# Attention walk rescheduled: probability transposes and value products issued in pairs, with scores, chunks, output projections and the last turn's tail placed anew

A Trainium2 kernel in raw Bass, reviewed for correctness before it was run.

## The reference

~~~python
import numpy as np
import jax
import jax.numpy as jnp
def _softmax(x, axis=-1):
    return jax.nn.softmax(x, axis=axis)
def _gelu(x):
    return jax.nn.gelu(x, approximate=True)
def _silu(x):
    return jax.nn.silu(x)
def _sigmoid(x):
    return jax.nn.sigmoid(x)
def _layernorm(x, axis=-1, eps=1e-05):
    m = jnp.mean(x, axis=axis, keepdims=True)
    v = jnp.var(x, axis=axis, keepdims=True)
    return (x - m) / jnp.sqrt(v + eps)
def _scatter_add(tgt, idx, src, axis=0):
    return tgt.at[idx].add(src)
def _segment_sum(src, seg, n):
    return jax.ops.segment_sum(src, seg, n)
kernel_name = 'mk_adaln_d1_jaxref_r8_d33931'
def setup_inputs(seed: int=0):
    np.random.seed(seed)
    _w = jnp.asarray
    def _L0_attn_setup():
        import jax, jax.numpy as jnp
        import numpy as np
        B, S, HID = (1, 512, 256)
        NH, NKV, D = (16, 4, 128)
        QPG = NH // NKV
        GROUP = (QPG + 2) * D
        TOTAL = NKV * GROUP
        key = jax.random.key(seed)
        k0, k1, k2 = jax.random.split(key, 3)
        x = jax.random.normal(k0, (B, S, HID), dtype=jnp.float32)
        weight_qkv = jax.random.normal(k1, (TOTAL, HID), dtype=jnp.float32) * 0.02
        weight_proj = jax.random.normal(k2, (HID, NH * D), dtype=jnp.float32) * 0.02
        return {'x': x, 'weight_qkv': weight_qkv, 'weight_proj': weight_proj}
    _L0_attn_in = _L0_attn_setup()
    def _L0_ffn_setup():
        import jax, jax.numpy as jnp
        import numpy as np
        HIDDEN = 256
        INTER = 1024
        SCALE = 64.0
        def fwht(x):
            orig_shape = x.shape
            n = orig_shape[-1]
            x = x.reshape(-1, n)
            h = 1
            while h < n:
                x = x.reshape(-1, n // (2 * h), 2, h)
                a, b = (x[:, :, 0, :], x[:, :, 1, :])
                x = jnp.stack([a + b, a - b], axis=2).reshape(-1, n)
                h *= 2
            return (x / jnp.sqrt(jnp.asarray(n, x.dtype))).reshape(orig_shape)
        key = jax.random.key(seed)
        ks = jax.random.split(key, 8)
        inp = jax.random.normal(ks[0], (4, 256, HIDDEN), dtype=jnp.float32)
        SU_ug = jnp.where(jax.random.bernoulli(ks[1], 0.5, (HIDDEN,)), 1.0, -1.0).astype(jnp.float32)
        SU_dp = jnp.where(jax.random.bernoulli(ks[2], 0.5, (INTER,)), 1.0, -1.0).astype(jnp.float32)
        Wscale_ug = jax.random.uniform(ks[3], (2 * INTER,), jnp.float32, 0.5, 1.5)
        Wscale_dp = jax.random.uniform(ks[4], (HIDDEN,), jnp.float32, 0.5, 1.5)
        W_up = jax.random.normal(ks[5], (INTER, HIDDEN), dtype=jnp.float32) * 0.02
        W_gate = jax.random.normal(ks[6], (INTER, HIDDEN), dtype=jnp.float32) * 0.02
        W_down = jax.random.normal(ks[7], (HIDDEN, INTER), dtype=jnp.float32) * 0.02
        return {'input': inp, 'SU_ug': SU_ug, 'SU_dp': SU_dp, 'Wscale_ug': Wscale_ug, 'Wscale_dp': Wscale_dp, 'W_up': W_up, 'W_gate': W_gate, 'W_down': W_down}
    _L0_ffn_in = _L0_ffn_setup()
    _L0_c = _w((lambda *s: np.random.randn(*s).astype(np.float32) * 0.05)(2, 256))
    _L0_wmod = _w((lambda *s: np.random.randn(*s).astype(np.float32) * 0.05)(256, 6 * 256) * 256 ** (-0.5))
    _d = {'L0_attn_x': _L0_attn_in['x'], 'L0_attn_weight_qkv': _L0_attn_in['weight_qkv'], 'L0_attn_weight_proj': _L0_attn_in['weight_proj'], 'L0_ffn_SU_ug': _L0_ffn_in['SU_ug'], 'L0_ffn_SU_dp': _L0_ffn_in['SU_dp'], 'L0_ffn_Wscale_ug': _L0_ffn_in['Wscale_ug'], 'L0_ffn_Wscale_dp': _L0_ffn_in['Wscale_dp'], 'L0_ffn_W_up': _L0_ffn_in['W_up'], 'L0_ffn_W_gate': _L0_ffn_in['W_gate'], 'L0_ffn_W_down': _L0_ffn_in['W_down'], 'L0_c': _L0_c, 'L0_wmod': _L0_wmod}
    _x0 = _d['L0_attn_x']
    _d['L0_attn_x'] = jax.random.normal(jax.random.fold_in(jax.random.key(seed), 1), (2, 1024, 256), dtype=_x0.dtype)
    del _x0
    return _d
def reference(L0_attn_x, L0_attn_weight_qkv, L0_attn_weight_proj, L0_ffn_SU_ug, L0_ffn_SU_dp, L0_ffn_Wscale_ug, L0_ffn_Wscale_dp, L0_ffn_W_up, L0_ffn_W_gate, L0_ffn_W_down, L0_c, L0_wmod):
    def _L0_attn_ref(x, weight_qkv, weight_proj):
        import jax, jax.numpy as jnp
        import numpy as np
        B, S, HID = (1, 512, 256)
        NH, NKV, D = (16, 4, 128)
        QPG = NH // NKV
        GROUP = (QPG + 2) * D
        TOTAL = NKV * GROUP
        b, s, _ = x.shape
        qkv = jnp.einsum('bsh,ph->bsp', x, weight_qkv).reshape(b, s, NKV, GROUP)
        q = qkv[..., :QPG * D].reshape(b, s, NKV, QPG, D)
        k = qkv[..., QPG * D:(QPG + 1) * D]
        v = qkv[..., (QPG + 1) * D:]
        scale = 1.0 / jnp.sqrt(jnp.float32(D))
        scores = jnp.einsum('bsgqd,btgd->bgqst', q, k) * scale
        causal = jnp.tril(jnp.ones((s, s), dtype=bool))
        scores = jnp.where(causal, scores, jnp.finfo(scores.dtype).min)
        attn = jax.nn.softmax(scores, axis=-1)
        out = jnp.einsum('bgqst,btgd->bsgqd', attn, v)
        out = out.reshape(b, s, NH * D)
        return jnp.einsum('bse,he->bsh', out, weight_proj)
    def _L0_ffn_ref(input, SU_ug, SU_dp, Wscale_ug, Wscale_dp, W_up, W_gate, W_down):
        import jax, jax.numpy as jnp
        import numpy as np
        HIDDEN = 256
        INTER = 1024
        SCALE = 64.0
        def fwht(x):
            orig_shape = x.shape
            n = orig_shape[-1]
            x = x.reshape(-1, n)
            h = 1
            while h < n:
                x = x.reshape(-1, n // (2 * h), 2, h)
                a, b = (x[:, :, 0, :], x[:, :, 1, :])
                x = jnp.stack([a + b, a - b], axis=2).reshape(-1, n)
                h *= 2
            return (x / jnp.sqrt(jnp.asarray(n, x.dtype))).reshape(orig_shape)
        n = SU_ug.shape[0]
        x = input.reshape(-1, n)
        x = fwht(x * SU_ug) / SCALE
        x_up = x @ W_up.T * (Wscale_ug[:INTER] * SCALE)
        x_gate = x @ W_gate.T * (Wscale_ug[INTER:] * SCALE)
        x = jax.nn.silu(x_gate) * x_up
        x = fwht(x * SU_dp) / SCALE
        x = x @ W_down.T * (Wscale_dp * SCALE)
        return x.reshape(input.shape)
    x = L0_attn_x
    mod = (_silu(L0_c) @ L0_wmod).reshape(L0_c.shape[0], 6, 1, -1)
    sa, ca, ga, sb, cb, gb = (mod[:, 0], mod[:, 1], mod[:, 2], mod[:, 3], mod[:, 4], mod[:, 5])
    ga = (2 * (ga >= 0) - 1) * jnp.maximum(jnp.abs(ga), 0.25)
    gb = (2 * (gb >= 0) - 1) * jnp.maximum(jnp.abs(gb), 0.25)
    h = _layernorm(x, axis=-1) * (1 + ca) + sa
    x = x + ga * _L0_attn_ref(h, L0_attn_weight_qkv, L0_attn_weight_proj)
    h = _layernorm(x, axis=-1) * (1 + cb) + sb
    x = x + gb * _L0_ffn_ref(h, L0_ffn_SU_ug, L0_ffn_SU_dp, L0_ffn_Wscale_ug, L0_ffn_Wscale_dp, L0_ffn_W_up, L0_ffn_W_gate, L0_ffn_W_down)
    return x
_drawn_inputs = setup_inputs
def setup_inputs(seed=0):
    import zlib
    import numpy as np
    out = dict(_drawn_inputs(seed))
    spreads = {}
    factors = {}
    for name, (base, spread) in spreads.items():
        noise = np.random.default_rng([zlib.crc32(name.encode()), seed]).standard_normal(out[name].shape)
        drawn = base * np.exp(spread * noise) if base else spread * noise
        out[name] = jnp.asarray(drawn.astype(out[name].dtype))
    for name, factor in factors.items():
        out[name] = (out[name] * factor).astype(out[name].dtype)
    return out
~~~

## The kernel before

This version passed the check below.

Parts that the change does not touch are left out, as marked.

~~~python
import numpy as np
import concourse.bass as bass
from concourse import mybir
from contextlib import ExitStack
F32 = mybir.dt.float32
F32R = mybir.dt.float32r
ALU = mybir.AluOpType
ACT = mybir.ActivationFunctionType
AX = mybir.AxisListType
P = 128
B, SEQ, HID = 2, 1024, 256
NKV, QPG, D = 4, 4, 128
INTER = 1024
KH = HID // P
NT = SEQ // P
NM = INTER // P
CH = 512
CT = CH // P
NC_B = SEQ // CH
LP = 2
QB = 32
NQ = P // QB
WIDE = SEQ + P
WHOLE = 1
NP = NT // LP
GW = (QPG + 1) * D
GV = 2 * D
NV = NT // 2
SCALE = float(D) ** -0.5
EPS = 1e-5
MASKED = -1e30
TURNS = B * NKV
NW = NT // 2
WINDOWS = [(NT - 1 - p, p) for p in range(NW)]
HEAD = 3
UNITS = []
for big, small in WINDOWS:
    UNITS += [(big, j) for j in range(HEAD)] + [(small, j) for j in range(small + 1)] + [(big, j) for j in range(HEAD, big + 1)]
NU = len(UNITS)
LAST = {i: max(n for n, u in enumerate(UNITS) if u[0] == i) for i in range(NT)}
SCORED = [i for pair in WINDOWS for i in pair]
FINISHED = [i for big, small in WINDOWS for i in (small, big)]
SA, CA, GA, SB, CB, GB = range(6)
QS = [[("q", h, half) for h in range(QPG)] for half in range(2)]
VS = [("v", 0, n) for n in range(NV)]
CHUNKS_FIRST = [("k", 0, 0)] + QS[0] + [("k", 0, 1)] + QS[1] + VS
CHUNKS_EVEN = [("k", 0, 0), ("k", 0, 1)] + QS[1] + VS + QS[0]
CHUNKS_ODD = [("k", 0, 0), ("k", 0, 1)] + QS[1] + QS[0]
LAG = 2
def chunks(t):
    if t % 2:
        return CHUNKS_ODD
    return CHUNKS_EVEN if t else CHUNKS_FIRST
def window(i):
    return min(i, NT - 1 - i)
CHUNKS_AT = [(4, 4, 3, 3), (3, 3, 2, 2)]
def walk():
    def scores(t, i):
        return [(t, "S", i, h) for h in range(QPG)]
    s7 = scores(0, NT - 1)
    out = [(0, "C", 0, 0), (0, "C", 1, 0), (0, "C", 2, 0), (0, "L0", 0, 0), (0, "C", 3, 0), (0, "L0", 1, 0), (0, "LH0", 0, 0),
           (0, "C", 4, 0), (0, "M", 0, 0), (0, "G", 0, 0)]
    for k in range(4):
        out += [(0, "C", 5 + k, 0), (0, "GA", k, 0)]
    out += [(0, "C", 9, 0), (0, "WM", 0, 0), (0, "WP", 0, 0), (0, "C", 10, 0)] + s7[:2]
    out += [(0, "C", 11, 0)] + s7[2:] + [(0, "C", 12, 0), (0, "C", 13, 0)]
    for t in range(TURNS):
        s0, s6 = scores(t, 0), scores(t, NT - 2)
        rest = [(t - 1, "Y", i, 0) for i in WINDOWS[-1][::-1]] if t else []
        out += [(t, "VS", 0, 0)] + s0[3 if t else 0:] + rest[:1] + ([s6[0]] if t else []) + rest[1:]
        out += [(t, "WP", 0, 0)] if t else []
        behind, due = [], []
        def value():
            n = behind.pop(0)
            out.append((t, "V", n, 0))
            if due and due[0][0] == 1:
                out.append((t, "Y", due.pop(0)[1], 0))
            for row in due:
                row[0] -= 1
            if n == LAST[UNITS[n][0]]:
                due.append([3 if n >= NU - 3 else 2, UNITS[n][0]])
        for p, pair in enumerate(WINDOWS):
            units = [n for n, u in enumerate(UNITS) if u[0] in pair]
            fill = [[] for _ in units]
            if p + 1 < NW:
                for k, item in enumerate([item for i in WINDOWS[p + 1] for item in scores(t, i)][p == 0 and t > 0:]):
                    fill[k + (p == 0) * (1 if not t else (k > 1) + (k > 2))].append(item)
            elif t + 1 < TURNS:
                left = [(t + 1, "C", c, 0) for c in range(len(chunks(t + 1)))]
                for k, many in enumerate(CHUNKS_AT[(t + 1) % 2]):
                    fill[k] += left[:many]
                    del left[:many]
                for h, item in enumerate(scores(t + 1, NT - 1) + scores(t + 1, 0)[:1]):
                    fill[len(CHUNKS_AT[0]) + h].append(item)
                fill[1].append((t + 1, "WM", 0, 0))
            if p == 1:
                for k, what in ((0, "LF"), (3, "LN"), (5, "L"), (6, "LH"), (7, "LL")):
                    fill[k].append((t, what, 0, 0))
            if p == 2 and t + 1 < TURNS:
                fill[3].append((t, "W", 0, 0))
            if p == 3 and t == 1:
                for k in range(5):
                    fill[k + 3].append((t, "GB", k, 0))
            if t + 1 == TURNS and p < 3:
                fill[(6, 4, 4)[p]].append((t, "B", p, 0))
            if t + 1 == TURNS and p == 3:
                fill[5].append((t, "H", 0, 0))
            for n, extra in zip(units, fill):
                transposes = [item for item in extra if item[1] == "L"]
                extra = [item for item in extra if item[1] != "L"]
                out += extra[:1] + [(t, "T", n, 0)] + extra[1:]
                behind.append(n)
                if len(behind) > LAG:
                    value()
                out += transposes
        while behind:
            if len(behind) == LAG and t + 1 < TURNS:
                value()
                out += scores(t + 1, 0)[1:3]
            value()
        assert [i for _, i in due] == list(WINDOWS[-1][::-1])
    for n, i in enumerate(WINDOWS[-1][::-1]):
        out += [(TURNS - 1, "Y", i, 0), (TURNS - 1, "P", n, 0)]
    return out
WALK = walk()
TURNED = [(t, what, k) for t, what, n, _ in WALK for k in {"T": (n,), "L": (0,)}.get(what, ())]
PIECES = [0, 1, 4, 5, 2, 3]
FIRST = [("G", 0), ("P", 2), ("R", 0), ("G", 1), ("P", 3), ("R", 1), ("G", 2), ("R", 2), ("D", 0), ("P", 4), ("G", 3), ("R", 3),
         ("D", 1), ("P", 5), ("D", 2), ("G", 4), ("R", 4), ("D", 3), ("L", 0), ("G", 5), ("R", 5), ("D", 4), ("L", 1),
         ("G", 6), ("R", 6), ("D", 5), ("L", 2), ("G", 7), ("R", 7), ("L", 3), ("D", 6)]
def halves(i, h):
    n = i * P + (h + 1) * QB if i != WHOLE else (i + 1) * P
    return (2, n // 2) if n > CH else (1, n)
def build(nc, x_in, wqkv, wv, wproj, wmod, c_cols, wug, wdn, su_ug, su_dp, ws_ug, ws_dp, ident_in, mask_in, had_in, out):
    ctx = ExitStack()
    with ctx:
        def sb(name, shape, dt=F32):
            return ctx.enter_context(nc.sbuf_tensor(name, shape, dt))
        def sem(name):
            return ctx.enter_context(nc.semaphore(name))
        x = sb("x", [P, B * NT, HID])
        h_hi = sb("h_hi", [P, KH, B * SEQ], F32R)
        h_lo = sb("h_lo", [P, KH, B * SEQ], F32R)
        q_hi = sb("q_hi", [P, QPG, SEQ], F32R)
        q_lo = sb("q_lo", [P, QPG, SEQ], F32R)
        q_first = sb("q_first", [P, NQ, QPG, QB])
        k_first = sb("k_first", [P, P])
        k_hi = sb("k_hi", [P, SEQ], F32R)
        k_lo = sb("k_lo", [P, SEQ], F32R)
        v_hi = sb("v_hi", [P, NT, D], F32R)
        v_lo = sb("v_lo", [P, NT, D], F32R)
        prob = sb("prob", [P, 2, QPG, SEQ + P])
        pt_hi = sb("pt_hi", [P, 3, CH], F32R)
        pt_lo = sb("pt_lo", [P, 3, CH], F32R)
        o_hi = sb("o_hi", [P, 2, CH], F32R)
        o_lo = sb("o_lo", [P, 2, CH], F32R)
        wv_raw = sb("wv_raw", [P, KH, GV])
        w_raw = sb("w_raw", [P, KH, GW])
        w_hi = sb("w_hi", [P, KH, GW], F32R)
        w_lo = sb("w_lo", [P, KH, GW], F32R)
        wp_raw = sb("wp_raw", [P, QPG, HID])
        wp_hi = sb("wp_hi", [P, QPG, HID], F32R)
        wp_lo = sb("wp_lo", [P, QPG, HID], F32R)
        raw_down = sb("raw_down", [P, NM * HID])
        sum_dn, dif_dn = (sb(name, [P, 2, KH, HID])[:, :, :, :] for name in ("sum_down", "dif_down"))
        had_r = [sb(f"had_r{n}", [P, P], F32R)[:, :] for n in range(2)]
        ga_row = sb("ga_row", [P, B, HID])
        gb_row = sb("gb_row", [P, B, HID])
        ws_row = sb("ws_row", [P, HID])
        cols = sb("cols", [P, 6, KH, B])
        ident = sb("ident", [P, P])
        mask_f = sb("mask_f", [P, SEQ + P - QB])
        nmax = sb("nmax", [P, 4, QPG])
        rsum = sb("rsum", [P, 4, QPG])
        rinv = sb("rinv", [P, 4, QPG])
        xhat0 = sb("xhat", [P, LP, HID])
        h320 = sb("h32", [P, KH, LP * P])
        stats = sb("stats", [P, 2, LP, 6])
        mv = sb("mv", [P, 2, LP, 2])
        vare = sb("vare", [P, 2, LP])
        rstd = sb("rstd", [P, 2, LP])
# ... lines 182 to 189 left out
        def part(start, *shape):
            size = int(np.prod(shape))
            names = "abcd"[:len(shape)]
            return flat[:, start:start + size].rearrange(
                f"p ({' '.join(names)}) -> p {' '.join(names)}", **dict(zip(names, shape)))
        wv_split = sb("wv_split", [P, 2, KH, GV], F32R)
        wv_hi, wv_lo = wv_split[:, 0, :, :], wv_split[:, 1, :, :]
        v_raw = raw_down[:, :].rearrange("p (g j d) -> p g j d", g=2, j=NT)
        xhat = [xhat0, part(0, LP, HID)]
        h32 = [h320, part(512, KH, LP * P)]
# ... lines 200 to 219 left out
        psum = [ctx.enter_context(nc.psum_tensor(f"ps{n}", [P, 2 * CH], F32)) for n in range(4)]
        S = [psum[0], psum[1]]
        T = [psum[2][:, 0:CH], psum[2][:, CH:2 * CH]]
        X = [psum[3][:, 0:CH], psum[3][:, CH:2 * CH]]
        O = [X[(window(i) + (i < CT)) % 2] for i in range(NT)]
# ... lines 225 to 242 left out
        LN_SLOTS = [2, 1, 1]
# ... lines 244 to 260 left out
        PER_PE = {qkv_done: 12, s_done: 32, t_done: NU, pv_done: NU, y_done: NT}
        PER_ACT = {qkv_hi: 10, first_s: 1 + QPG, v_raw_s: 2, v_hi_s: 2, exp_done: 32, pth_done: NU, oh_done: NT}
        PER_DVE = {qkv_lo: 10, v_lo_s: 2, max_done: 32, ptl_done: NU, ol_done: NT, add_done: NT}
        PER_POOL = {prob_done: 32, rinv_done: 32}
        per = {s.name: n for d in (PER_PE, PER_ACT, PER_DVE, PER_POOL) for s, n in d.items()}
        def this(s, t, k):
            return (t + 1) * per[s.name] + k
        def multiplied(t, c):
            return this(qkv_done, t, c) + t % 2 * 2
        def bank_number(t, c):
            return (c if t == 0 else c - len(chunks(t))) % 4
        def bank(t, c):
            if t == 0 and c >= 8:
# ... lines 274 to 276 left out
        def nth(t, c):
            return len([x for x in chunks(t)[:c] if (x[0] == "v") == (chunks(t)[c][0] == "v")]) + 1
        def ring(t, what, n=0):
            return T[TURNED.index((t, what, n)) % 2]
# ... lines 281 to 288 left out
        def evicted(t, c):
            s = v_raw_s if chunks(t)[c][0] == "v" else qkv_lo
            return s, this(s, t, nth(t, c))
        def scored(i, h):
            return SCORED.index(i) * QPG + h + 1
        def place(i):
            return window(i) % 2 * 2 + (i < CT)
        def row(i, h, start=0, stop=None):
            at = WIDE - (i + 1) * P if i >= CT else 0
            return prob[:, window(i) % 2, h, at + start:at + (halves(i, h)[0] * halves(i, h)[1] if stop is None else stop)]
# ... lines 299 to 316 left out
        def ln_step(r, b, g, slot):
            if r == 1:
                return b * NKV + g, b * -NT + g * LP + NT, b * -1 + 1, b
            n = g * LN_SLOTS[r] + slot
            return n, r // 2 * NT + n * LP, r // 2, r // 2
        def sum_slot(piece):
            return piece - 4 if piece > 3 else 2 + piece % 2
        def halves_of(piece):
            return raw_sum[sum_slot(piece)], raw[piece][:, 1, :]
        W = [[S[1][:, 0:CH], S[1][:, CH:2 * CH]] if n == 1 else T for n in range(len(PIECES))]
        def g_slot(m, first=False):
            return 2 if m == NM - 1 else m % 3 if first else m % 2
        def ln_bank(r, b, g, slot):
            if r == 1:
# ... lines 331 to 334 left out
        def _(sp):
# ... lines 336 to 353 left out
            sp.dma_start(mask_f[:, :], mask_in).then_inc(small_s, 16)
            for t in range(TURNS):
                sp.wait_ge(wp_ready, t + 1)
                sp.dma_start(wp_raw[:, :, :],
                             wproj[t % NKV, :, :].rearrange("p (h n) -> p h n", h=QPG)).then_inc(wpraw_s, 16)
                if t == 0:
                    load_x(2)
                    load_x(3)
                if t + 1 < TURNS:
                    sp.wait_ge(w_ready, t + 1)
                    sp.dma_start(w_raw[:, :, :],
                                 wqkv[(t + 1) % NKV, :, :].rearrange("p (k n) -> p k n", k=KH)).then_inc(wraw_s, 16)
                if t % 2 and t + 1 < TURNS:
                    sp.wait_ge(wv_ready, (t + 1) // 2)
                    sp.dma_start(wv_raw[:, :, :], wv[(t + 1) // 2 % 2, :, :].rearrange("p (k n) -> p k n", k=KH)).then_inc(wvraw_s, 16)
            sp.wait_ge(v_lo_s, this(v_lo_s, TURNS - 1, 2))
            sp.dma_start(raw_down[:, :], wdn).then_inc(raw_s[4], 16)
            sp.dma_start(raw[0], wug[0, :, :].rearrange("p (k n) -> p k n", k=KH)).then_inc(raw_s[0], 16)
            sp.wait_ge(t_done, this(t_done, TURNS - 1, LAST[WINDOWS[2][0]] + 1))
            sp.dma_start(had_f, had_in.rearrange("p (a n) -> p a n", a=2)).then_inc(had_s, 16)
            for n in range(1, 4):
                done = [m for m, (i, j) in enumerate(UNITS) if window(i) % 2 == n // 2]
                sp.wait_ge(t_done, this(t_done, TURNS - 1, done[-1] + 1))
                sp.dma_start(raw[n], wug[n, :, :].rearrange("p (k n) -> p k n", k=KH)).then_inc(raw_s[n], 16)
            with sp.Fori(0, B * NC_B) as c:
# ... lines 379 to 385 left out
        def _(pool):
            g_ = nc.gpsimd
            for s, n in PER_POOL.items():
                pool.sem_inc(s, n)
            pool.sem_inc(wp_ready, 1)
# ... lines 391 to 403 left out
            def split_wv(t):
                pool.wait_ge(wvraw_s, (t // 2 + 1) * 16)
                if t:
                    pool.wait_ge(qkv_done, multiplied(t - 1, len(chunks(t - 1))))
                g_.tensor_scalar(wv_hi, wv_raw[:, :, :], 1.0, 1.0, ALU.mult, ALU.mult).then_inc(wv_hi_s, 1)
                pool.wait_ge(wv_hi_s, t // 2 + 1)
                g_.tensor_tensor(wv_lo, wv_raw[:, :, :], wv_hi.bitcast(F32), ALU.subtract).then_inc(wv_ready, 1)
            for r, slots in enumerate(LN_SLOTS):
                if r:
                    pool.sem_inc(ln[r]["lo"], slots)
# ... lines 414 to 418 left out
            def butterfly(stage):
# ... lines 420 to 424 left out
                else:
                    pool.wait_ge(fly_s, 1)
                    for one, z in enumerate((sum_dn, dif_dn)):
                        g_.tensor_tensor(w[:, 0, :, one, :], z[:, 0, :, :], z[:, 1, :, :], ALU.add)
                        last = g_.tensor_tensor(w[:, 1, :, one, :], z[:, 0, :, :], z[:, 1, :, :], ALU.subtract)
# ... lines 430 to 439 left out
            def first_high():
                pool.wait_ge(last_fly_s, 1)
                for k, z in enumerate(halves_of(PIECES[0])):
                    last = g_.tensor_scalar(raw_hi[0][:, k, :], z, 1.0, 1.0, ALU.mult, ALU.mult)
                last.then_inc(rhi_s, 1)
            def raw_low_part(n):
                pool.wait_ge(rhi_s, n + 1)
                for k, z in enumerate(halves_of(PIECES[n])):
                    last = g_.tensor_tensor(raw_lo[n][:, k, :], z, raw_hi[n][:, k, :].bitcast(F32), ALU.subtract)
                last.then_inc(rlo_s, 1)
# ... lines 450 to 461 left out
            def normalise(t, i, h):
# ... lines 463 to 468 left out
                if i != WHOLE and i < CT and h < NQ - 1:
                    g_.memset(prob[:, window(i) % 2, h, i * P + (h + 1) * QB:(i + 1) * P], 0.0)
                g_.tensor_scalar(row(i, h), row(i, h), rinv[:, at, h:h + 1], 1.0, ALU.mult, ALU.mult).then_inc(prob_done, 1)
            for t, what, n, h in WALK:
                if what == "G":
# ... lines 474 to 476 left out
                    last.then_inc(zero_s, 1)
                if what == "LF":
                    ln_rstd(1, t // NKV, t % NKV, 0)
                if what == "S":
                    normalise(t, n, h)
                if what == "LL":
                    ln_low(1, t // NKV, t % NKV, 0)
                if what == "W":
                    pool.wait_ge(wraw_s, (t + 2) * 16)
                    pool.wait_ge(qkv_done, multiplied(t, len(chunks(t))))
                    split_w()
                    pool.wait_ge(w_hi_s, t + 1)
# ... lines 489 to 497 left out
                if what == "B" and n == 2:
                    last_butterfly(PIECES[0])
                    first_high()
                if what == "WM":
                    scale_wp(t)
                if what == "WP":
                    split_wp(t)
            raw_low_part(0)
# ... lines 506 to 521 left out
        def _(act):
            a_ = nc.scalar
            for s, n in PER_ACT.items():
                act.sem_inc(s, n)
            for r, slots in enumerate(LN_SLOTS):
                act.sem_inc(ln[r]["h32"], slots)
                act.sem_inc(ln[r]["hi"], slots)
# ... lines 529 to 555 left out
            def chunk(t, c):
                what, h, half = chunks(t)[c]
                act.wait_ge(qkv_done, multiplied(t, c + 1))
                span = slice(half * CH, (half + 1) * CH)
                if what == "v":
                    if half == 0:
                        act.wait_ge(v_lo_s, this(v_lo_s, t, 0))
                    a_.activation(v_raw[:, :, 2 * half:2 * half + 2, :],
                                  bank(t, c).rearrange("p (j g d) -> p g j d", j=2, g=2), ACT.Copy).then_inc(v_raw_s, 1)
                elif what == "k":
                    if half == 0:
                        a_.activation(k_first[:, :], bank(t, c)[:, 0:P], ACT.Copy).then_inc(first_s, 1)
                    a_.activation(k_hi[:, span], bank(t, c), ACT.Copy).then_inc(qkv_hi, 1)
                else:
                    if half == 0:
                        a_.activation(q_first[:, :, h, :], by_squares(bank(t, c)[:, 0:P]), ACT.Copy, scale=SCALE).then_inc(first_s, 1)
                    a_.activation(query_chunk(q_hi, h, half), by_squares(bank(t, c)), ACT.Copy, scale=SCALE).then_inc(qkv_hi, 1)
            def weights_high(n):
                piece = PIECES[n]
                for k in range(KH):
                    act.wait_ge(fmm_s, n * KH + k + 1)
                    if piece < 4:
                        a_.activation(wu_hi[:, k, piece * CH:(piece + 1) * CH], W[n][k], ACT.Identity,
                                      scale=su_u[:, k:k + 1]).then_inc(fhi_s, 1)
                    else:
                        for one in range(2):
                            m = 2 * (piece - 4) + one
                            last = a_.activation(wd_hi[k][:, m, :], W[n][k][:, one * HID:(one + 1) * HID],
                                                 ACT.Identity, scale=su_d[:, 4 * k + m:4 * k + m + 1])
                        last.then_inc(fhi_s, 1)
            def raw_high(n, only=None):
                act.wait_ge(last_fly_s, n + 1)
                if n == 1:
                    act.wait_ge(s_done, this(s_done, TURNS - 1, 32))
                if n == 4:
                    act.wait_ge(fmm_s, KH)
                for k, z in enumerate(halves_of(PIECES[n])):
                    if only in (None, k):
                        last = a_.activation(raw_hi[n][:, k, :], z, ACT.Copy)
                if only != 0:
                    last.then_inc(rhi_s, 1)
            waiting = []
            def exps():
                while waiting:
                    t, i, h = waiting.pop(0)
                    nb, w = halves(i, h)
                    act.wait_ge(max_done, this(max_done, t, scored(i, h)))
                    a_.activation(row(i, h).rearrange("p (a n) -> p a n", a=nb),
                                  score_banks(i, h).rearrange("p (a n) -> p a n", a=nb)[:, :, 0:w],
                                  ACT.Exp, bias=nmax[:, place(i), h:h + 1], scale=-1.0,
                                  accum_out=rsum[:, place(i), h:h + 1]).then_inc(exp_done, 1)
            for t, what, n, h in WALK:
                if what == "C":
                    if t == 0:
                        exps()
                    chunk(t, n)
                    exps()
                if what == "L0":
                    ln_modulate(0, 0, 1, n)
                if what == "VS":
                    exps()
                    v_high(t)
                if what == "L":
                    exps()
                    ln_modulate(1, t // NKV, t % NKV, 0)
                if what == "S":
                    exps()
                    waiting.append((t, n, h))
                if what == "T":
                    act.wait_ge(t_done, this(t_done, t, n + 1))
                    a_.activation(pt_hi[:, n % 3, :], ring(t, "T", n), ACT.Copy).then_inc(pth_done, 1)
                    if n != NU - 1:
                        exps()
                    if t == TURNS - 1 and n in (NU - 4, NU - 3):
                        raw_high(1, n - NU + 4)
                if what == "H":
                    act.wait_ge(had_s, 16)
                    for a in range(2):
                        last = a_.activation(had_r[a], had_f[:, a, :], ACT.Copy)
                    last.then_inc(consts, 1)
                if what == "P":
                    weights_high(n)
                    if n == 0:
                        raw_high(3)
                if what == "V" and n == LAST[UNITS[n][0]]:
                    i = UNITS[n][0]
                    act.wait_ge(pv_done, this(pv_done, t, n + 1))
                    a_.activation(by_head(o_hi[:, out_slot(i), :]), head_order(O[i]), ACT.Copy).then_inc(oh_done, 1)
                    if t == TURNS - 1 and n == NU - 1:
                        raw_high(2)
            act.wait_ge(small_s, 5 * 16)
            a_.activation(sc[:, 1, :, :], sc[:, 0, :, :], ACT.Silu)
            def gate(c, m):
                act.wait_ge(g32_s, c * NM + m + 1)
                act.wait_ge(gu_s, c * NM + m + 1)
                a_.activation(silu[:, m % 2, :], S[m % 2][:, 0:CH], ACT.Silu,
                              scale=ws_u[:, NM + m:NM + m + 1]).then_inc(silu_s, 1)
            def gated_high(m):
                act.wait_ge(g32_s, m + 3)
                a_.activation(g_hi[:, g_slot(m, True), :], g32[:, m % 2, :], ACT.Copy).then_inc(ghi_s, 1)
            for what, n in FIRST:
                if what == "P":
                    weights_high(n)
                if what == "G":
                    gate(0, n)
                if what == "R":
                    gated_high(n)
                    if n < 2:
                        raw_high(n + 4)
                if what == "L":
                    ln_modulate(2, 0, n, 0)
            with act.Fori(1, B * NC_B) as c:
                for m in range(NM):
                    gate(c, m)
        @block.vector
        def _(dve):
            v_ = nc.vector
            for s, n in PER_DVE.items():
                dve.sem_inc(s, n)
            dve.sem_inc(ln[0]["lo"], LN_SLOTS[0])
            dve.sem_inc(g32_s, 2)
            dve.sem_inc(scaled_s, KH)
            count = [0]
            def link(ins):
                count[0] += 1
                ins.then_inc(dve_self, 1)
                dve.wait_ge(dve_self, count[0])
            dve.wait_ge(silu_e, 1)
            link(v_.tensor_scalar(sc[:, 2, :, :], sc[:, 1, :, :], 1.0, None, ALU.add))
            link(v_.reciprocal(sc[:, 3, :, :], sc[:, 2, :, :]))
            link(v_.tensor_tensor(sc[:, 1, :, :], sc[:, 0, :, :], sc[:, 3, :, :], ALU.mult))
            v_.tensor_copy(scb[:, :, :, :], sc[:, 1, :, :].unsqueeze(3).to_broadcast([P, KH, B, P])).then_inc(silu_c, 1)
# ... lines 688 to 770 left out
            def chunk(t, c):
                what, h, half = chunks(t)[c]
                span = slice(half * CH, (half + 1) * CH)
                dve.wait_ge(qkv_hi, this(qkv_hi, t, nth(t, c)))
# ... lines 775 to 799 left out
            for t, what, n, h in WALK:
                if what == "C" and chunks(t)[n][0] != "v":
                    chunk(t, n)
                if what == "P":
# ... lines 804 to 810 left out
                if what == "GA":
                    gates(n)
                if what == "GB":
                    gate_down(n)
                if what == "VS":
                    v_low(t)
                if what == "LF":
                    dve.wait_ge(x_in_s[2], (B - 1) * NC_B * 16)
                    dve.wait_ge(add_done, this(add_done, t, 0))
                    ln_front(1, t // NKV, t % NKV, 0)
                if what == "LN":
                    ln_normalise(1, t // NKV, t % NKV, 0)
                if what == "LH":
                    ln_high(1, t // NKV, t % NKV, 0)
                if what == "S":
                    nb, w = halves(n, h)
                    dve.wait_ge(s_done, this(s_done, t, scored(n, h)))
                    scores = score_banks(n, h).rearrange("p (a n) -> p a n", a=nb)[:, :, 0:w]
                    stop = SEQ if n != WHOLE else SEQ + P - (h + 1) * QB
                    late = mask_f[:, stop - nb * w:stop].rearrange("p (a n) -> p a n", a=nb)
                    v_.tensor_tensor_reduce(scores, scores, late, -1.0, 3.0e38, ALU.add, ALU.min,
                                            nmax[:, place(n), h:h + 1]).then_inc(max_done, 1)
                if what == "T":
                    dve.wait_ge(pth_done, this(pth_done, t, n + 1))
                    v_.tensor_tensor(pt_lo[:, n % 3, :], ring(t, "T", n), pt_hi[:, n % 3, :].bitcast(F32),
                                     ALU.subtract).then_inc(ptl_done, 1)
                if what == "V" and n == LAST[UNITS[n][0]]:
                    i = UNITS[n][0]
                    dve.wait_ge(oh_done, this(oh_done, t, FINISHED.index(i) + 1))
                    v_.tensor_tensor(by_head(o_lo[:, out_slot(i), :]), head_order(O[i]), by_head(o_hi[:, out_slot(i), :].bitcast(F32)),
                                     ALU.subtract).then_inc(ol_done, 1)
                if what == "Y":
                    dve.wait_ge(y_done, this(y_done, t, FINISHED.index(n) + 1))
                    tile = x[:, t // NKV * NT + n, :]
                    v_.tensor_tensor(tile, O[n][:, 0:HID], tile, ALU.add).then_inc(add_done, 1)
            def gated(c, m):
# ... lines 847 to 849 left out
            def gated_high(c, m):
                dve.wait_ge(g32_s, c * NM + m + 3)
                v_.tensor_copy(g_hi[:, g_slot(m), :], g32[:, m % 2, :]).then_inc(ghi_s, 1)
            def gated_low(c, m, first=False):
                dve.wait_ge(ghi_s, c * NM + m + 1)
                v_.tensor_tensor(g_lo[:, g_slot(m, first), :], g32[:, m % 2, :], g_hi[:, g_slot(m, first), :].bitcast(F32),
                                 ALU.subtract).then_inc(g_ok, 1)
            def product(c, m):
# ... lines 858 to 898 left out
        def _(pe):
            mm, tr = nc.tensor.matmul, nc.tensor.transpose
            for s, n in PER_PE.items():
                pe.sem_inc(s, n)
            def three(dst, w_h, w_l, r_h, r_l, start, stop):
                mm(dst, w_h, r_h, start=start, stop=False)
                mm(dst, w_h, r_l, start=False, stop=False)
                return mm(dst, w_l, r_h, start=False, stop=stop)
            for r, slots in enumerate(LN_SLOTS):
                pe.sem_inc(ln[r]["tr"], slots)
            def modulation(dst, v):
# ... lines 910 to 914 left out
            def ln_transpose(r, b, g, slot):
                n = ln_step(r, b, g, slot)[0]
                if r == 0:
                    pe.wait_ge(ln[r]["h32"], n + 1)
                elif r == 2 and n > 0:
                    pe.wait_ge(ln[r]["h32"], n)
                pe.wait_ge(ln[r]["xhat"], n + 1)
# ... lines 922 to 934 left out
            def modulations():
                pe.wait_ge(wmod_s[1], 16)
                pe.wait_ge(ln[0]["h32"], LN_SLOTS[0] + NP)
                for v in (SB, CB):
                    modulation(T[1][:, v * KH * B:(v + 1) * KH * B], v)
                for v, dst in ((GA, X[0]), (GB, X[1])):
                    for b in range(B):
                        for a in range(KH):
# ... lines 943 to 945 left out
            def chunk(t, c):
                what, h, half = chunks(t)[c]
                if t == c == 0:
                    pe.wait_ge(w_key_s, 1)
                if c == (0 if t else 1):
                    pe.wait_ge(w_ready, t + 1)
                if t and c < 4:
                    pe.wait_ge(exp_done, this(exp_done, t - 1, scored(WINDOWS[-1][1], (0, 2, 1, 3)[bank_number(t, c)])))
                if c == 0 and t == NKV:
                    pe.wait_ge(ln[1]["lo"], LN_SLOTS[1] + NKV)
                if t == 0 and c in (0, 5):
                    pe.wait_ge(ln[0]["hi" if c == 0 else "lo"], LN_SLOTS[0] + (4 if c else 2))
                if t == 0 and c in (8, 9):
                    pe.wait_ge(mods_read, 1)
                elif c >= 4:
                    pe.wait_ge(*evicted(t, c - (2 if t == 0 and c > 9 else 4)))
                if what == "v":
# ... lines 963 to 986 left out
            def weights(n):
                if n == 0:
                    pe.wait_ge(ptl_done, (TURNS + 1) * NU)
                    pe.wait_ge(consts, 1)
                if n == 1:
                    pe.wait_ge(exp_done, this(exp_done, TURNS - 1, 32))
                pe.wait_ge(rlo_s, n + 1)
                if n > 1:
# ... lines 995 to 999 left out
            for t, what, n, h in WALK:
# ... lines 1001 to 1009 left out
                if what == "S":
                    e = scored(n, h)
                    if e <= 2 and t:
                        last = len(chunks(t))
                        for c in (last - 4, last - 3) if e == 1 else (last - 2, last - 1):
                            pe.wait_ge(*evicted(t, c))
                    elif e <= QPG and not t:
                        pe.wait_ge(*evicted(t, 9))
                    if e > 2:
# ... lines 1019 to 1037 left out
                if what == "T":
                    i, j = UNITS[n]
                    if t == n == 0:
                        pe.wait_ge(zero_s, 1)
                    pe.wait_ge(*ring_free(t, "T", n))
                    for q in range(QPG):
                        if j == 0:
                            pe.wait_ge(prob_done, this(prob_done, t, scored(i, q)))
                        last = tr(ring(t, "T", n)[:, q * P:(q + 1) * P], row(i, q, j * P, (j + 1) * P), ident[:, :])
                    last.then_inc(t_done, 1)
                if what == "V":
                    i, j = UNITS[n]
                    p = window(i)
                    if j == 0 and t == p == 0:
                        pe.wait_ge(*evicted(t, len(chunks(t)) - (2 if i >= CT else 1)))
                    elif j == 0 and i >= CT:
                        pe.wait_ge(add_done, this(add_done, t, 2 * p - 1))
                    elif j == 0:
                        pe.wait_ge(add_done, this(add_done, t, 2 * p))
                    if n == 0:
                        pe.wait_ge(v_lo_s, this(v_lo_s, t, 1))
                    if i == NT - 1 and j == CT:
                        pe.wait_ge(v_lo_s, this(v_lo_s, t, 2))
                    pe.wait_ge(pth_done, this(pth_done, t, n + 1))
# ... lines 1062 to 1077 left out
            def gate_up(c, m):
# ... lines 1079 to 1086 left out
                last.then_inc(gu_s, 1)
            def down(c, m, first=False):
                if m == 0:
                    pe.wait_ge(scaled_s, (c + 1) * KH)
                pe.wait_ge(g_ok, c * NM + m + 1)
                for tile in range(CT):
                    at = slice(tile * P, (tile + 1) * P)
                    last = three(X[tile // 2][:, tile % 2 * HID:(tile % 2 + 1) * HID],
                                 g_hi[:, g_slot(m, first), at], g_lo[:, g_slot(m, first), at],
                                 wd_hi[m // 4][:, m % 4, :], wd_lo[m // 4][:, m % 4, :], m == 0 and tile % 2 == 0, m == NM - 1 and tile % 2 == 1)
                    if m == NM - 1 and tile % 2:
                        last.then_inc(dn_s, 1)
            for what, n in FIRST:
                if what == "P":
                    weights(n)
                if what == "G":
                    if n == 0:
                        pe.wait_ge(ln[1]["lo"], TURNS + LN_SLOTS[1])
                    if n == 1:
                        pe.wait_ge(wf_ok, KH * 2)
# ... lines 1107 to 1113 left out
                if what == "L":
                    if n == 0:
                        pe.wait_ge(wf_ok, KH * len(PIECES))
                    ln_transpose(2, 0, n, 0)
            with pe.Fori(1, B * NC_B) as c:
# ... lines 1119 to 1128 left out
def kernel(**inputs):
    import concourse.bacc as bacc
    from concourse.bass_utils import run_bass_kernel_spmd
    def get(name):
        return np.asarray(inputs[name])
    x = np.ascontiguousarray(get("L0_attn_x").reshape(B * NT, P, HID))
    w = get("L0_attn_weight_qkv").reshape(NKV, GW + D, KH, P)
    wv = w[:, GW:].reshape(NKV // 2, GV, KH, P).transpose(0, 3, 2, 1).reshape(NKV // 2, P, KH * GV)
# ... lines 1137 to 1143 left out
    had = np.array([[1.0]])
    while len(had) < P:
        had = np.block([[had, had], [had, -had]])
    had = np.concatenate([had / n ** 0.5 for n in (HID, INTER)], axis=1).astype(np.float32)
# ... lines 1148 to 1159 left out
    for name, a in arrays.items():
        a = np.ascontiguousarray(a)
        feed[f"in_{name}"] = a
        args.append(nc.dram_tensor(f"in_{name}", a.shape, mybir.dt.from_np(a.dtype), kind="ExternalInput").ap())
    args.append(nc.dram_tensor("out_y", (B * NT, P, HID), F32, kind="ExternalOutput").ap())
# ... lines 1165 to 1168 left out
~~~

## The change

The change rewrites `walk()`, the one list that PE, DVE, ACT and Pool follow, so that two transposes `T` are issued back to back and followed by their two value products `V`. Scores, next-turn projection chunks, layer-norm steps and weight splits go into numbered places ahead of, between or behind those pairs, and each finished row's output projection `Y` comes one pair later. In the last turn the units from 28 on go back to single steps with a lag of two, so that the feed-forward preparation can overlap the end of attention. At a transpose, ScalarE now flushes pending exponentials only after the second transpose of a pair, or after a single one in the tail.

~~~diff
--- before.py
+++ after.py
@@ -52,74 +52,75 @@
         return CHUNKS_ODD
     return CHUNKS_EVEN if t else CHUNKS_FIRST
 def window(i):
     return min(i, NT - 1 - i)
-CHUNKS_AT = [(4, 4, 3, 3), (3, 3, 2, 2)]
+CHUNKS_AT = [(3, 3, 3, 3, 2), (2, 2, 2, 2, 2)]
+def alone(t, n):
+    return t == TURNS - 1 and n > LAST[WINDOWS[2][0]] + 1
 def walk():
     def scores(t, i):
         return [(t, "S", i, h) for h in range(QPG)]
     s7 = scores(0, NT - 1)
     out = [(0, "C", 0, 0), (0, "C", 1, 0), (0, "C", 2, 0), (0, "L0", 0, 0), (0, "C", 3, 0), (0, "L0", 1, 0), (0, "LH0", 0, 0),
            (0, "C", 4, 0), (0, "M", 0, 0), (0, "G", 0, 0)]
     for k in range(4):
         out += [(0, "C", 5 + k, 0), (0, "GA", k, 0)]
-    out += [(0, "C", 9, 0), (0, "WM", 0, 0), (0, "WP", 0, 0), (0, "C", 10, 0)] + s7[:2]
+    out += [(0, "C", 9, 0), (0, "WM", 0, 0), (0, "C", 10, 0)] + s7[:2]
     out += [(0, "C", 11, 0)] + s7[2:] + [(0, "C", 12, 0), (0, "C", 13, 0)]
     for t in range(TURNS):
         s0, s6 = scores(t, 0), scores(t, NT - 2)
-        rest = [(t - 1, "Y", i, 0) for i in WINDOWS[-1][::-1]] if t else []
-        out += [(t, "VS", 0, 0)] + s0[3 if t else 0:] + rest[:1] + ([s6[0]] if t else []) + rest[1:]
-        out += [(t, "WP", 0, 0)] if t else []
-        behind, due = [], []
-        def value():
-            n = behind.pop(0)
-            out.append((t, "V", n, 0))
-            if due and due[0][0] == 1:
-                out.append((t, "Y", due.pop(0)[1], 0))
-            for row in due:
-                row[0] -= 1
-            if n == LAST[UNITS[n][0]]:
-                due.append([3 if n >= NU - 3 else 2, UNITS[n][0]])
-        for p, pair in enumerate(WINDOWS):
-            units = [n for n, u in enumerate(UNITS) if u[0] in pair]
-            fill = [[] for _ in units]
-            if p + 1 < NW:
-                for k, item in enumerate([item for i in WINDOWS[p + 1] for item in scores(t, i)][p == 0 and t > 0:]):
-                    fill[k + (p == 0) * (1 if not t else (k > 1) + (k > 2))].append(item)
-            elif t + 1 < TURNS:
-                left = [(t + 1, "C", c, 0) for c in range(len(chunks(t + 1)))]
-                for k, many in enumerate(CHUNKS_AT[(t + 1) % 2]):
-                    fill[k] += left[:many]
-                    del left[:many]
-                for h, item in enumerate(scores(t + 1, NT - 1) + scores(t + 1, 0)[:1]):
-                    fill[len(CHUNKS_AT[0]) + h].append(item)
-                fill[1].append((t + 1, "WM", 0, 0))
-            if p == 1:
-                for k, what in ((0, "LF"), (3, "LN"), (5, "L"), (6, "LH"), (7, "LL")):
-                    fill[k].append((t, what, 0, 0))
-            if p == 2 and t + 1 < TURNS:
-                fill[3].append((t, "W", 0, 0))
-            if p == 3 and t == 1:
-                for k in range(5):
-                    fill[k + 3].append((t, "GB", k, 0))
-            if t + 1 == TURNS and p < 3:
-                fill[(6, 4, 4)[p]].append((t, "B", p, 0))
-            if t + 1 == TURNS and p == 3:
-                fill[5].append((t, "H", 0, 0))
-            for n, extra in zip(units, fill):
-                transposes = [item for item in extra if item[1] == "L"]
-                extra = [item for item in extra if item[1] != "L"]
-                out += extra[:1] + [(t, "T", n, 0)] + extra[1:]
-                behind.append(n)
-                if len(behind) > LAG:
-                    value()
-                out += transposes
-        while behind:
-            if len(behind) == LAG and t + 1 < TURNS:
-                value()
-                out += scores(t + 1, 0)[1:3]
-            value()
-        assert [i for _, i in due] == list(WINDOWS[-1][::-1])
+        if t:
+            out += [(t - 1, "Y", WINDOWS[-1][1], 0)] + s0 + [(t, "VS", 0, 0), (t - 1, "Y", WINDOWS[-1][0], 0), (t, "WP", 0, 0)]
+        else:
+            out += s0 + [(t, "VS", 0, 0)]
+        ahead, between, behind = ([[] for _ in range(NU // 2)] for _ in range(3))
+        def put(places, items):
+            for n, item in zip(places, items):
+                (between if n % 2 else ahead)[n // 2].append(item)
+        put([0, 1, 3, 5] if t else [1, 2, 3, 4], s6)
+        put([6, 7, 8, 9] if t else [5, 6, 7, 8], scores(t, 1))
+        put([9, 10, 11, 13], scores(t, 5))
+        put([14, 15, 16, 17], scores(t, 2))
+        put([18, 19, 21, 22], scores(t, 4))
+        put([23, 24, 25, 25], scores(t, 3))
+        put([9, 12, 15, 17], [(t, what, 0, 0) for what in ("LF", "LN", "LH", "LL")])
+        behind[7].append((t, "L", 0, 0))
+        if t == 0:
+            put([3], [(t, "WP", 0, 0)])
+        if t + 1 < TURNS:
+            put([21], [(t, "W", 0, 0)])
+            left = [(t + 1, "C", c, 0) for c in range(len(chunks(t + 1)))]
+            for k, many in enumerate(CHUNKS_AT[(t + 1) % 2]):
+                put([27 + k] * many, left)
+                del left[:many]
+            put([28], [(t + 1, "WM", 0, 0)])
+            put([32, 33, 34, 35], scores(t + 1, NT - 1))
+            if t == 1:
+                put(range(30, 35), [(t, "GB", k, 0) for k in range(5)])
+        else:
+            put([6, 13, 22], [(t, "B", k, 0) for k in range(3)])
+        due = []
+        for g in range(NU // 2):
+            if alone(t, 2 * g):
+                continue
+            if 2 * g + 1 < NU - 1 and not (t + 1 == TURNS and g == 12):
+                between[g] += [(t, "Y", row, 0) for row in due]
+                due = []
+            due += [UNITS[n][0] for n in (2 * g, 2 * g + 1) if n == LAST[UNITS[n][0]]]
+            out += ahead[g] + [(t, "T", 2 * g, 0), (t, "T", 2 * g + 1, 0)] + between[g]
+            if alone(t, 2 * g + 2):
+                out += [(t, "Y", row, 0) for row in due[:1]]
+                break
+            out += [(t, "V", 2 * g, 0), (t, "V", 2 * g + 1, 0)] + behind[g]
+        if t + 1 == TURNS:
+            first = LAST[WINDOWS[2][0]] + 2
+            for n in range(first, NU):
+                out += [(t, "T", n, 0)] + ([(t, "H", 0, 0)] if n == 32 else []) + [(t, "V", n - 2, 0)]
+                if n - 2 == LAST[WINDOWS[2][0]]:
+                    due = [(t, "Y", WINDOWS[2][0], 0)]
+                elif n == first + 2:
+                    out += due
+            out += [(t, "V", NU - 2, 0), (t, "V", NU - 1, 0)]
     for n, i in enumerate(WINDOWS[-1][::-1]):
         out += [(TURNS - 1, "Y", i, 0), (TURNS - 1, "P", n, 0)]
     return out
 WALK = walk()
@@ -623,9 +624,9 @@
                     waiting.append((t, n, h))
                 if what == "T":
                     act.wait_ge(t_done, this(t_done, t, n + 1))
                     a_.activation(pt_hi[:, n % 3, :], ring(t, "T", n), ACT.Copy).then_inc(pth_done, 1)
-                    if n != NU - 1:
+                    if n % 2 or alone(t, n):
                         exps()
                     if t == TURNS - 1 and n in (NU - 4, NU - 3):
                         raw_high(1, n - NU + 4)
                 if what == "H":
~~~

## The check

The check is the build for the chip, then a run in the instruction-level simulator with its race detector on. The run must end, and the outputs must be finite and agree with the reference within bounds. The ways it can end:

A. it passes
B. a data race: two accesses to the same memory (SBUF, PSUM or DRAM) that nothing orders, a PSUM bank conflict among them
C. a semaphore race: a wait that different increments can meet, or an increment or clear that is not ordered with a wait and can change what the wait sees
D. deadlock or hang: instructions wait on each other for ever, whether the build finds the cycle, the simulator stops, or the run times out
E. NaN or inf turns up in an output or on the way
F. wrong values: finite, but they differ from the reference by more than the check allows
G. a read of memory that was never written or still holds another tile's data, or an access out of bounds
H. the build refuses the kernel: no space, an operand or instruction that the hardware rules do not allow, or a check of the builder such as low-precision accumulation
I. the chip stops the program with an error

## The review, before the run

Constants: the four windows have nine units each, so NU = 36. `LAST` is 0→3, 7→8, 1→13, 6→17, 2→23, 5→26, 3→33, 4→35. `FINISHED` is 0, 7, 1, 6, 2, 5, 3, 4.

**Last turn, rows 2 and 5 (least trusted).** `alone` is true for n > 27, so the paired loop must stop after g = 13 (units 26 and 27).
- g = 11 finishes row 2, so `due` = [2].
- g = 12 is skipped by `not (t + 1 == TURNS and g == 12)`, so `due` stays [2].
- g = 13 is not skipped, since 27 < 35 and g is not 12. `between[13]` receives Y 2 and `due` becomes [].
- `due +=` then adds row 5, because unit 26 is `LAST[5]`.
- `alone(t, 28)` holds, so `due[:1]` emits Y 5 and the loop breaks before V 26 and V 27.

The resulting order is T26, T27, …, Y 2, **Y 5**, T28, V26, and so on. V26 is the product that finishes row 5. The tail emits Y 5 again at `n == first + 2`, where it belongs. The slice `due[:1]` only makes sense for `due` = [2, 5], which needs g = 13 skipped too.

Semaphore values at the early Y 5, t = 7:
- DVE waits for `y_done` ≥ 8·8 + 6 = 70. Five rows of this turn are projected, so it stands at 69.
- The sixth projection consumes row 5's `o_hi` and `o_lo`. PE's `Y` code is not shown, but `ol_done` likely guards it, at 70, and DVE's subtract waits for `oh_done` at 70 before it raises `ol_done`.
- ACT raises `oh_done` to 70 only at V26, after `pv_done` ≥ 8·36 + 27 = 315. PE has completed products through V25, which gives 314.
- PE's V26 comes after Y 5 in PE's own stream. DVE's `o_lo` for row 5 also comes after its Y 5 wait.

PE and DVE both wait for work that lies later in their own streams, and ACT and Pool stall behind them. Without the stall, the second Y 5 would add row 5 twice.

**Other turns, Y placement.** Y 0, 7, 1, 6, 2, 5 land in `between` 2, 5, 7, 9, 12, 14, each after its row's last V and before the V that waits on its `add_done`. Rows 3 and 4 are emitted at the next turn's start. Safe.

**pt slots.** `pt_hi[:, n % 3]` needs V n−3 before T n in PE order. That holds for the pairs and for T28 (V25) and T29 (V26). The Trainium skill's page "TensorE: Matmul & The Clock Gate" states that matmuls complete in program order, so `t_done` covers the reuse.

**T ring.** `TURNED` is rebuilt from `WALK`, so L after V15 shifts the parity consistently. The body of `ring_free` is not shown, but it is keyed on the same list.

**Scores.** The order is still 7, 0, 6, 1, 5, 2, 4, 3. Reuse of `prob`, `nmax` and `rsum` is safe: S 5 begins after T8, S 4 after T17, and next-turn S 7 after T26.

**ACT flush.** Every score is flushed by a later S, odd T, C, L or VS before its row's first T. Skipping even n closes no cycle.

**LH ahead of L.** DVE reaches LH in `between[7]`, while L is in `behind[7]`. PE needs only `ptl` 14 and 15, row 1's `o_lo` and xhat, all earlier on DVE, so L proceeds.

**Chunks and weights.** Counts are 14 and 10, matching `chunks`. They follow S 3 and the flush at T27. W stays at 21. The first WP at 3 precedes Y 0. VS after `s0` still follows all of the previous turn's products.

**Shapes, dtypes, numerics.** Untouched.

Chances: A 4, B 2, C 1, D 90, E 0, F 2, G 0, H 1, I 0.
Forecast: D.

## The result

The version deadlocked.

~~~text
DeadlockException: Deadlock detected!
simulate(): machine quiescent with 66 timeline(s) still parked — deadlock:
  core 0 I-109: parked on SemWait { wait: SyncWait { sync_type: semaphore, id: 172, ant_name: Some("transposed"), wait_mode: sem_ge_imm, wait_value: Some(324), wait_reg: None }, receive_overhead_ns: 0 }
  core 0 I-11702: parked on DeviceAcquire { device: Engine { engine: PE, component: WAIT_STAGE }, role: OTHER, parts: DeviceParts { mask: 65535, mode: 0 } }
  core 0 I-11702: parked on SemWait { wait: SyncWait { sync_type: semaphore, id: 177, ant_name: Some("o_lo_done"), wait_mode: sem_ge_imm, wait_value: Some(70), wait_reg: None }, receive_overhead_ns: 29 }
  core 0 I-11703: parked on DeviceAcquire { device: Engine { engine: PE, component: WAIT_STAGE }, role: OTHER, parts: DeviceParts { mask: 65535, mode: 0 } }
  core 0 I-11704: parked on DeviceAcquire { device: Engine { engine: PE, component: WAIT_STAGE }, role: OTHER, parts: DeviceParts { mask: 65535, mode: 0 } }
  core 0 I-11705: parked on DeviceAcquire { device: Engine { engine: PE, component: WAIT_STAGE }, role: OTHER, parts: DeviceParts { mask: 65535, mode: 0 } }
  core 0 I-11706: parked on DeviceAcquire { device: Engine { engine: PE, component: WAIT_STAGE }, role: OTHER, parts: DeviceParts { mask: 65535, mode: 0 } }
  core 0 I-11707: parked on DeviceAcquire { device: Engine { engine: PE, component: WAIT_STAGE }, role: OTHER, parts: DeviceParts { mask: 65535, mode: 0 } }
  core 0 I-11708: parked on DeviceAcquire { device: Engine { engine: PE, component: WAIT_STAGE }, role: OTHER, parts: DeviceParts { mask: 65535, mode: 0 } }
  core 0 I-11709: parked on DeviceAcquire { device: Engine { engine: PE, component: WAIT_STAGE }, role: OTHER, parts: DeviceParts { mask: 65535, mode: 0 } }
  core 0 I-11718: parked on DeviceAcquire { device: Engine { engine: PE, component: WAIT_STAGE }, role: OTHER, parts: DeviceP
~~~

## The repair

A later version passed the same check. Against the failing version:

~~~diff
--- before.py
+++ after.py
@@ -102,19 +102,18 @@
         for g in range(NU // 2):
             if alone(t, 2 * g):
                 continue
             if 2 * g + 1 < NU - 1 and not (t + 1 == TURNS and g == 12):
                 between[g] += [(t, "Y", row, 0) for row in due]
                 due = []
             due += [UNITS[n][0] for n in (2 * g, 2 * g + 1) if n == LAST[UNITS[n][0]]]
             out += ahead[g] + [(t, "T", 2 * g, 0), (t, "T", 2 * g + 1, 0)] + between[g]
             if alone(t, 2 * g + 2):
-                out += [(t, "Y", row, 0) for row in due[:1]]
                 break
             out += [(t, "V", 2 * g, 0), (t, "V", 2 * g + 1, 0)] + behind[g]
         if t + 1 == TURNS:
             first = LAST[WINDOWS[2][0]] + 2
             for n in range(first, NU):
                 out += [(t, "T", n, 0)] + ([(t, "H", 0, 0)] if n == 32 else []) + [(t, "V", n - 2, 0)]
                 if n - 2 == LAST[WINDOWS[2][0]]:
                     due = [(t, "Y", WINDOWS[2][0], 0)]
                 elif n == first + 2:
~~~

## Why

**Fault.** In `walk()`, the flush of `due` at g = 13 and the `due[:1]` line below it together emit the last turn's `Y` of row 5 before the product that finishes that row.

The skip `not (t + 1 == TURNS and g == 12)` covers only g = 12. Row 2 enters `due` at g = 11, because unit 23 is its last. It stays there through g = 12 and is flushed into `between[13]` at g = 13. Then `due +=` adds row 5, because unit 26 is `LAST[5]`. Since `alone(7, 28)` is true, the line `out += [(t, "Y", row, 0) for row in due[:1]]` runs with `due` = [5], and the loop breaks before V26 and V27 are appended.

The walk reads T26, T27, Y 2, Y 5, T28, V26, T29, V27, T30, V28, Y 5. Row 5 is projected twice, the first time before V26.

**How the message arises.** PE and DVE both follow `WALK` in order and both act on `Y` and `V`, so in each of these two streams the early Y 5 precedes V26.

- On PE, the projection of Y 5 waits first, and V26 comes later. The tool shows I-11702, held at PE's wait stage, on `o_lo_done` ≥ 70. With eight increments per turn, that is `this(ol_done, 7, 6)` = 8·8 + 6, and row 5 is sixth in `FINISHED`.
- The increment to 70 belongs to DVE's subtract at V26. In DVE's stream it comes after Y 5, whose `dve.wait_ge(y_done, ...)` also needs 70. Only five rows of this turn are projected, which gives 69.
- Without DVE's own wait the subtract would still be blocked. It needs `oh_done` 70, which ACT raises only after `pv_done` ≥ 8·36 + 27 = 315. PE reaches that at V26, behind its parked Y 5.

So PE waits for DVE's V26, and DVE waits for PE's Y 5. A second path leads through ACT back to PE's V26.

The other wait shown, `transposed` ≥ 324, equals 8·36 + 36, the last transpose. SP's `sp.wait_ge(t_done, ...)` for n = 2 asks for exactly that, since windows 1 and 3 end at unit 35. It is a consequence: PE stopped before T28.

**Repair.** It deletes the `due[:1]` line and nothing else. Y 2 still comes from `between[13]`, and Y 5 now comes only from the tail's `elif n == first + 2`, that is at n = 30. That place fits both sides:

- V26, at n = 28, has completed row 5.
- V30, which opens row 3 and waits for `add_done` ≥ 64 + 6 = 70, is emitted at n = 32, after Y 5.
- V27 opens row 4 and needs 64 + 5 = 69, which Y 2 supplies.

This cures the cause. The premature projection is gone, and so is the duplicate, which would have added to row 5's tile of `x` a second time had the streams moved on (not run).

The g = 12 skip, the paired T and V order, `CHUNKS_AT`, the moved `WP`, the `put` places and the new flush test in ACT are unchanged in the version that passes. None of them deadlocks on its own.

**Not settled.** PE's `Y` code and the semaphore names are left out, so `o_lo_done` is matched to `ol_done` by name and value. The message is cut off, so the waits of DVE, ACT and Pool are derived from the code and not seen. What value `due` was meant to hold at the deleted line is not shown.

## On a chip

It would hang on a chip as well: the waits form a closed circle through in-order engine streams, and no timing can raise `ol_done` to 70. This rests on the code, and on the Trainium skill's page "Debugging Trainium Hangs", which names unsatisfiable semaphore waits as a usual cause of kernel hangs; no chip run is shown.

## The review in hindsight

The review named the cause and the letter. What decided it was stepping `due` through g = 11, 12 and 13 with real row numbers, which showed that `due[:1]` holds row 5 and not row 2. The second step was to place Y 5 against V26 in PE's and in DVE's stream. The predicted value of 70 for `ol_done` is the one the tool reports for PE.

One statement goes further than the code shown: "ACT and Pool stall behind them". ACT is clear, since its T28 needs a transpose that PE has not reached. After row 3's scores, Pool has no further item of the last turn's walk in the branches shown, and `raw_low_part(0)` depends on Pool's own `first_high`. Where Pool stops lies in left-out lines or is not shown.

The sentence that `due[:1]` "needs g = 13 skipped too" describes one consistent form. The repair took the other, deleting the line and keeping the flush at g = 13. Both give the order T26, T27, Y 2, T28, V26.

## What to carry to other kernels

When one generated list drives all engines, write out its items around every switch between loop forms, and check that each item appears exactly once and, on each engine that acts on both, after the item that makes its data. Step the pending list through the last trips with real values, because a flush on one trip can leave a later line with other contents than it needs. Then check each wait against its own stream: a wait that needs an increment which depends on a later item of the same stream can never be met.
